# A change to a kernel

A Trainium2 kernel in raw Bass. Each change is traced through the code before it is run; then its result is given, and at the end why.

## The inputs

From the reference program:

~~~python
kernel_name = 'mk_conv_seq_d1_conv_nchw256_fca91c'
_drawn_inputs = setup_inputs
def setup_inputs(seed: int = 0):
    np.random.seed(seed)
    _w = jnp.asarray
    def _rec_inputs():
        import jax
        import jax.numpy as jnp
        _gk = jax.random.key(seed)
        x = -0.0002091 + 1 * jax.random.normal(jax.random.fold_in(_gk, 1), (32, 256, 56, 56), jnp.float32)
        return x
    x = _rec_inputs()
    def _L0_conv_setup():
        import jax, jax.numpy as jnp
        import numpy as np
        N, C, H, W = (32, 256, 56, 56)
        COUT = 256
        E = 4
        D = 64
        EPS = 1e-05
        def _batchnorm(x, scale, bias):
            m = jnp.mean(x, axis=(0, 2, 3), keepdims=True)
            v = jnp.var(x, axis=(0, 2, 3), keepdims=True)
            xn = (x - m) * jax.lax.rsqrt(v + EPS)
            return xn * scale[None, :, None, None] + bias[None, :, None, None]
        key = jax.random.key(seed)
        ks = jax.random.split(key, 8)
        x = jax.random.normal(ks[0], (N, C, H, W), dtype=jnp.float32)
        dw_w = jax.random.normal(ks[1], (C, 1, 3, 3), dtype=jnp.float32) * 0.1
        bn1_scale = jnp.ones((C,), jnp.float32)
        bn1_bias = jnp.zeros((C,), jnp.float32)
        proj_w = jax.random.normal(ks[2], (D, C), dtype=jnp.float32) * 0.05
        proj_b = jnp.zeros((D,), jnp.float32)
        prototypes = jax.random.normal(ks[3], (E, D), dtype=jnp.float32) * 0.02
        gamma = jnp.array(1.0, jnp.float32)
        expert_w = jax.random.normal(ks[4], (E, COUT, C), dtype=jnp.float32) * 0.05
        bn2_scale = jnp.ones((COUT,), jnp.float32)
        bn2_bias = jnp.zeros((COUT,), jnp.float32)
        return {'x': x, 'dw_w': dw_w, 'bn1_scale': bn1_scale, 'bn1_bias': bn1_bias, 'proj_w': proj_w, 'proj_b': proj_b, 'prototypes': prototypes, 'gamma': gamma, 'expert_w': expert_w, 'bn2_scale': bn2_scale, 'bn2_bias': bn2_bias}
    _L0_conv_all = _L0_conv_setup()
    _L0_conv_in = {k: v for k, v in _L0_conv_all.items() if k in ('dw_w', 'bn1_scale', 'bn1_bias', 'proj_w', 'proj_b', 'prototypes', 'gamma', 'expert_w', 'bn2_scale', 'bn2_bias', )}
    del _L0_conv_all
    return {
        "x": x,
        "L0_conv_dw_w": _L0_conv_in["dw_w"],
        "L0_conv_bn1_scale": _L0_conv_in["bn1_scale"],
        "L0_conv_bn1_bias": _L0_conv_in["bn1_bias"],
        "L0_conv_proj_w": _L0_conv_in["proj_w"],
        "L0_conv_proj_b": _L0_conv_in["proj_b"],
        "L0_conv_prototypes": _L0_conv_in["prototypes"],
        "L0_conv_gamma": _L0_conv_in["gamma"],
        "L0_conv_expert_w": _L0_conv_in["expert_w"],
        "L0_conv_bn2_scale": _L0_conv_in["bn2_scale"],
        "L0_conv_bn2_bias": _L0_conv_in["bn2_bias"],
    }
def setup_inputs(seed=0):
    import zlib
    import numpy as np
    out = dict(_drawn_inputs(seed))
    spreads = {'L0_conv_bn1_scale': (1.0, 0.2),
     'L0_conv_bn1_bias': (0.0, 0.1),
     'L0_conv_proj_b': (0.0, 0.676),
     'L0_conv_bn2_scale': (1.0, 0.2),
     'L0_conv_bn2_bias': (0.0, 0.1)}
    factors = {}
    for name, (base, spread) in spreads.items():
        noise = np.random.default_rng([zlib.crc32(name.encode()), seed]).standard_normal(out[name].shape)
        drawn = base * np.exp(spread * noise) if base else spread * noise
        out[name] = jnp.asarray(drawn.astype(out[name].dtype))
    for name, factor in factors.items():
        out[name] = (out[name] * factor).astype(out[name].dtype)
    return out
~~~

## The kernel

This version passes the check below. Parts that the changes do not touch are left out, as marked.

~~~python
from contextlib import ExitStack
import concourse.bass as bass
from concourse import mybir
fp32 = mybir.dt.float32
f32r = mybir.dt.float32r
ALU = mybir.AluOpType
ACT = mybir.ActivationFunctionType
AX = mybir.AxisListType
N, C, H, W = 32, 256, 56, 56
E, D, COUT = 4, 64, 256
EPS = 1e-5
P = 128
# ... lines 13 to 27 stand in the diff
SLOTS = 4
BANK = 512
BLOCKS = COUT // 32
def tap(dy, dx):
    return 3 * (dy + 1) + dx + 1
def span(d, n):
    return max(0, -d), min(n, n - d)
def wait(engine, sem, value):
    if isinstance(value, int) and value <= 0:
        return
    engine.wait_ge(sem, value)
def exists(unit):
    return not isinstance(unit, int) or unit >= 0
def build(nc, x, dw, bn1s, bn1b, projT, projb, proto, protoT, gamma, expT, bn2s, bn2b, out):
    conv = nc.dram_tensor("conv_scratch", (G, P, PIX), fp32, kind="Internal").ap()
# ... lines 43 to 53 stand in the diff
            return ctx.enter_context(nc.sbuf_tensor(name, shape, dt))
        def sem(name):
# ... lines 56 to 61 stand in the diff
        y32 = sb("y_full", [P, 2, G, CH])
        yh = sb("y_high", [P, SLOTS, G, CH], f32r)
        yl = sb("y_low", [P, SLOTS, G, CH], f32r)
        wload = yb[:, 0, 0:G * E * COUT].rearrange("p (k n) -> p k n", k=G)
        pload = yb[:, 1, 0:G * D].rearrange("p (k n) -> p k n", k=G)
# ... lines 67 to 74 left out
        logit_t = sb("logit_pixels", [P, TILES, 32])
        top = sb("top_logit", [P, TILES])
        centered = sb("centered", [P, 2, TILES, E])
        ex = sb("exps", [P, 2, TILES, E])
        total = sb("exp_sum", [P, TILES])
        inv_total = sb("exp_sum_inverse", [P, TILES])
# ... lines 81 to 92 stand in the diff
        block_mv = sb("block_mean_var", [P, BLOCKS, 2])
        block_st = sb("block_stats_out", [P, BLOCKS, 3])
        channel_st = sb("channel_stats", [P, G, 4, 3])
        bnp = sb("bn_params", [P, 4, G])
        mv = sb("mean_var", [P, G, 2])
# ... lines 98 to 104 left out
        pn2 = sb("prototype_norms", [P, 2])
        banks = [ctx.enter_context(nc.psum_tensor(f"bank{i}", [P, BANK], fp32)) for i in range(8)]
        expert_ps = [(banks[0], banks[1]), (banks[2], banks[3])]
        q_ps = banks[4]
# ... lines 109 to 118 stand in the diff
        cross_ready, q_ready = sem("q_cross_ready"), sem("q_ready")
        turned, top_ready = sem("logits_turned"), sem("top_ready")
# ... lines 121 to 127 stand in the diff
        q_done, qq_ready = sem("q_done"), sem("qq_ready")
        dist_done, logits_ready = sem("dist_done"), sem("logits_ready")
        centered_ready, exp_ready, gates_ready = sem("centered_ready"), sem("exp_ready"), sem("gates_ready")
        experts_done, mix_begun, mixed = sem("experts_done"), sem("mix_begun"), sem("mixed")
        transposed, mix_measured = sem("transposed"), sem("mix_measured")
        mix_out = [sem(f"mix_stored{i}") for i in range(SLOTS)]
        x_again = [sem(f"x_reloaded{i}") for i in range(RING)]
        mix_in = [sem(f"mix_reloaded{i}") for i in range(RING)]
# ... lines 136 to 153 stand in the diff
                sp.dma_start(qb[D:P, :], projb.rearrange("(p a) -> p a", a=1)).then_inc(params, 16)
                sp.dma_start(pload, projT.rearrange("(k p) d -> p k d", k=G)).then_inc(params, 16)
                sp.dma_start(wload, expT.rearrange("(k p) n -> p k n", k=G)).then_inc(params, 16)
                sp.wait_ge(cleared, 1)
# ... lines 158 to 183 stand in the diff
                    if not (last and j + SLOTS - 1 >= SLOTS):
                        wait(sp, y_high, c)
                        load_chunk(c + SLOTS - 1, (j + SLOTS - 1) % SLOTS)
                    sp.wait_ge(transposed, TILES * (c + 1))
                    for a in range(4):
                        sp.dma_start(mix_blocks[c, a], mo[32 * a:32 * a + 32, j // 2, :, j % 2]).then_inc(mix_out[j], 16)
            staged(sp, ITS2, body2)
# ... lines 191 to 206 stand in the diff
            for k in range(RING - 1):
                load_pair(k // G, k % G, k)
            def body3(it, last):
                for k in range(RING):
                    u = RING * it + k
                    ahead = k + RING - 1
                    slot = ahead % RING
                    sp.wait_ge(out_ready, u + 1)
                    sp.dma_start(out_units[u], yb[:, k, :]).then_inc(out_stored[k], 16)
# ... lines 216 to 224 stand in the diff
            pool.wait_ge(ident_cleared, 1)
            nc.gpsimd.affine_select(out=ident[:, :], in_=ident[:, :], compare_op=ALU.not_equal, fill=1.0, base=0,
                                    pattern=[[-1, P]], channel_multiplier=1).then_inc(ident_ready, 1)
            def body2(it, last):
                for j in range(SLOTS):
                    c = SLOTS * it + j
                    pool.wait_ge(y_high, c + 1)
                    nc.gpsimd.tensor_tensor(yl[:, j], y32[:, j % 2], yh[:, j].bitcast(fp32),
                                            ALU.subtract).then_inc(y_low, 1)
            staged(pool, ITS2, body2)
        @block.scalar
# ... lines 236 to 278 stand in the diff
                if piece == 0:
                    act.wait_ge(conv_in[j % SLOTS], 16 * (it + 1 + j // SLOTS))
                    wait(act, y_low, c - 1)
                    wait(act, experts_done, 2 * TILES * (c - SLOTS + 1))
                g = piece // 2
                y = (y32[:, j % 2], yh[:, j % SLOTS])[piece % 2]
                done = nc.scalar.activation(y[:, g].rearrange("p (t a i) -> p a t i", t=TILES, i=32),
                                            cv[:, j % SLOTS, g].rearrange("p (a t i) -> p a t i", t=TILES, i=32),
                                            ACT.Relu,
                                            scale=aff[:, 0, 0, g:g + 1], bias=aff[:, 0, 1, g:g + 1])
                if piece == 3:
                    done.then_inc(y_high, 1)
            def cross(c, j):
                act.wait_ge(q_done, c + 1)
                wait(act, q_ready, c)
                nc.scalar.activation(q_cross[:, :], q_ps[D:P, :], ACT.Identity, bias=qb[D:P, :]).then_inc(cross_ready, 1)
            def square(c, j):
                act.wait_ge(q_ready, c + 1)
                nc.scalar.activation(qq[D:P, j % 2], qq[0:D, j % 2], ACT.Square).then_inc(qq_ready, 1)
            def logits(c, j):
                act.wait_ge(dist_done, c + 1)
                wait(act, centered_ready, c - 1)
                nc.scalar.activation(logit_rows[:, j % 2], q_ps[:, 0:P], ACT.Identity,
                                     scale=gam[:, 2:3], bias=pn2[:, 1:2]).then_inc(logits_ready, 1)
            def exps(c, j):
                act.wait_ge(centered_ready, c + 1)
                wait(act, gates_ready, c - 1)
                nc.scalar.activation(ex[:, j % 2], centered[:, j % 2], ACT.Exp).then_inc(exp_ready, 1)
            def begin_mix(c, j, t):
                if t == 0:
                    act.wait_ge(gates_ready, c + 1)
                act.wait_ge(experts_done, 2 * (TILES * c + t) + 1)
                wait(act, transposed, TILES * (c - 1) + t + 1)
                nc.scalar.activation(mix[:, t], expert_ps[t % 2][0][:, 0:COUT], ACT.Copy,
                                     scale=gate[:, j % 2, t, 0:1]).then_inc(mix_begun, 1)
# ... lines 314 to 320 left out
            def body2(it, last):
                for j in range(SLOTS):
                    c = SLOTS * it + j
                    more, two_more = not (last and j + 1 >= SLOTS), not (last and j + 2 >= SLOTS)
                    begin_mix(c, j, 0)
                    if more:
# ... lines 327 to 347 stand in the diff
                for k in range(RING):
# ... lines 349 to 374 stand in the diff
                wait(pe, logits_ready, c)
                passes = [(w, y, k) for k in range(G) for w, y in ((proj_for_high, yh), (proj_for_low, yl))]
                for i, (w, y, k) in enumerate(passes):
                    done = nc.tensor.matmul(q_ps[:, :], w[:, k, :], y[:, j % SLOTS, k, :],
                                            start=i == 0, stop=i == len(passes) - 1)
                done.then_inc(q_done, 1)
            def distances(c, j):
                pe.wait_ge(qq_ready, c + 1)
                pixels = qq[:, j % 2, :].rearrange("p (t a i) -> p a t i", t=TILES, i=32)
                for a in range(4):
                    done = nc.tensor.matmul(q_ps[32 * a:32 * a + 32, 0:P], to_dist[:, :], pixels[:, a],
                                            start=True, stop=True)
                done.then_inc(dist_done, 1)
            def experts(c, j, t):
                for half in range(2):
                    if half == 0:
                        wait(pe, expert_added, (E - 2) * (TILES * c + t - 2) + 1)
                    else:
                        wait(pe, mixed, TILES * c + t - 1)
                    passes = [(y, w, k) for k in range(G) for y, w in ((yh, wh), (yh, wl), (yl, wh))]
                    for i, (y, w, k) in enumerate(passes):
                        done = nc.tensor.matmul(expert_ps[t % 2][half][:, :], y[:, j, k, t * P:(t + 1) * P],
                                                w[:, k, half * BANK:(half + 1) * BANK],
                                                start=i == 0, stop=i == len(passes) - 1)
                    done.then_inc(experts_done, 1)
# ... lines 400 to 402 left out
            def body2(it, last):
                for j in range(SLOTS):
                    c = SLOTS * it + j
                    more = not (last and j + 1 >= SLOTS)
# ... lines 407 to 416 left out
        def _(dve):
            steps = [0]
            def then(instruction):
                instruction.then_inc(setup, 1)
                steps[0] += 1
                dve.wait_ge(setup, steps[0])
# ... lines 423 to 428 stand in the diff
                                     (pload[:, :, 0:D], proj_for_high[:, :, 0:D], proj_for_high[:, :, D:2 * D])):
                then(nc.vector.tensor_copy(high, whole))
# ... lines 431 to 474 stand in the diff
                norm_steps[0] += 1
                dve.wait_ge(norm_step, norm_steps[0])
            def normalise(n):
                nc.vector.tensor_scalar(var_eps[:, :], mv[:, :, 1], EPS, None, ALU.add).then_inc(var_ready, 1)
                dve.wait_ge(root_ready, n + 1)
                step(nc.vector.reciprocal(inverse[:, :], root_of[:, :]))
                step(nc.vector.tensor_tensor(newton[:, :], inverse[:, :], inverse[:, :], ALU.mult))
                step(nc.vector.tensor_tensor(newton[:, :], newton[:, :], var_eps[:, :], ALU.mult))
                step(nc.vector.tensor_scalar(newton[:, :], newton[:, :], -0.5, 1.5, ALU.mult, ALU.add))
                step(nc.vector.tensor_tensor(inverse[:, :], inverse[:, :], newton[:, :], ALU.mult))
                step(nc.vector.tensor_tensor(aff[:, n, 0], inverse[:, :], bnp[:, 2 * n], ALU.mult))
# ... lines 486 to 494 stand in the diff
                wait(dve, dist_done, c - 1)
                nc.vector.tensor_tensor(qq[0:D, j % 2], q_ps[0:D, :], q_cross[:, :], ALU.add).then_inc(q_ready, 1)
            def turn(c, j):
                dve.wait_ge(logits_ready, c + 1)
                wait(dve, centered_ready, c)
# ... lines 500 to 510 left out
            def sum_exps(c, j):
                dve.wait_ge(exp_ready, c + 1)
                wait(dve, gates_ready, c)
                nc.vector.tensor_reduce(out=total[:, :], in_=ex[:, j % 2], axis=AX.X,
                                        op=ALU.add).then_inc(total_ready, 1)
# ... lines 516 to 518 left out
            def gates(c, j):
                dve.wait_ge(inverse_ready, c + 1)
                wait(dve, mixed, TILES * (c - 1))
                nc.vector.tensor_tensor(gate[:, j % 2], ex[:, j % 2],
                                        inv_total[:, :].unsqueeze(2).broadcast_to([P, TILES, E]),
                                        ALU.mult).then_inc(gates_ready, 1)
            def add_expert(c, j, t, e):
                if e == 1:
                    dve.wait_ge(mix_begun, TILES * c + t + 1)
                else:
                    dve.wait_ge(expert_added, (E - 2) * (TILES * c + t) + e - 1)
# ... lines 530 to 543 left out
            def measure(c, it, j, t):
# ... lines 545 to 549 left out
                done = nc.vector.bn_stats(st2[:, pair, b, :], mo[:, pair, b].rearrange("p r q -> p (r q)"))
                if t == TILES - 1:
                    done.then_inc(mix_measured, 1)
            def aggregate(it):
                dve.wait_ge(mix_measured, SLOTS * (it + 1))
                nc.vector.tensor_scalar(st2_all[:, it, :, 0], st2[:, 0, :, 0], float(SLOTS), None, ALU.mult)
                for b in range(BLOCKS):
                    done = nc.vector.bn_aggr(body_mv[:, b, :], st2[:, :, b, :])
                done.then_inc(body_aggregated, 1)
                dve.wait_ge(body_aggregated, it + 1)
                nc.vector.tensor_copy(st2_all[:, it, :, 1], body_mv[:, :, 0])
                nc.vector.tensor_scalar(st2_all[:, it, :, 2], body_mv[:, :, 1], float(SLOTS * P), None,
                                        ALU.mult).then_inc(stats2_kept, 1)
# ... lines 563 to 565 left out
            def body2(it, last):
                for j in range(SLOTS):
                    c = SLOTS * it + j
                    more = not (last and j + 1 >= SLOTS)
# ... lines 570 to 586 left out
            staged(dve, ITS2, body2)
            transpose(CHUNKS - 1, ITS2 - 1, SLOTS - 1, TILES - 1)
            for j in range(2):
                for t in range(TILES):
# ... lines 591 to 603 stand in the diff
            def body3(it, last):
                for k in range(RING):
                    dve.wait_ge(x_again[k], 16 * (it + 1))
                    dve.wait_ge(mix_in[k], 16 * (it + 1))
# ... lines 608 to 614 stand in the diff
    from concourse.bass_utils import run_bass_kernel_spmd
    arr = {k.replace("L0_conv_", ""): np.asarray(v) for k, v in inputs.items()}
    laid = {
        "x": arr["x"],
        "dw": arr["dw_w"].reshape(C, 9),
# ... lines 620 to 633 left out
~~~

## The check

Each version is built for the chip and then run in the instruction-level simulator with its race detector on. The run must end, and the outputs must be finite and agree with the reference within bounds. A version can fail by a data race, a semaphore race, a deadlock, NaN or inf, wrong values, a read of memory that it has not written, or a refusal by the build. The simulator fills memory that was never written with NaN and refuses most reads of bytes that still belong to an earlier tile.

## Change 1, to the kernel above

~~~diff
--- before.py
+++ after.py
@@ -13,15 +13,20 @@
 G = C // P
 HW = H * W
 PIX = N * HW
-UNITS = N * G
-RING = 4
+IMAGES = 2
+BLOCKS0 = P // 32
+QUARTER = HW // 4
+Q_ROWS = H // 4
+SUB_ROWS = Q_ROWS // 2
 ROWS = 8
 PARTS = H // ROWS
 TAPS = [(dy, dx) for dy in (-1, 0, 1) for dx in (-1, 0, 1)]
-PE_TAPS = [[(0, 0), (-1, 0), (1, 0)], [(0, 0), (-1, 0), (1, 0), (0, -1)]]
+PE_TAPS = [[(0, 0)], [(0, 0), (-1, 0)]]
 DVE_TAPS = [[t for t in TAPS if t not in on_pe] for on_pe in PE_TAPS]
 MAX_PE_TAPS = max(map(len, PE_TAPS))
 HALF = HW // 2
+UNITS = N * G
+RING = 4
 TILES = 4
 CH = TILES * P
 CHUNKS = PIX // CH
@@ -43,11 +48,13 @@
     mixd = nc.dram_tensor("mixed_scratch", (G, P, PIX), fp32, kind="Internal").ap()
     x_units = x.rearrange("n (g p) h w -> (n g) p (h w)", g=G)
     out_units = out.rearrange("n (g p) h w -> (n g) p (h w)", g=G)
-    conv_units = conv.rearrange("g p (n q) -> n g p q", n=N)
+    conv_images = conv.rearrange("g p (n q) -> g n p q", n=N)
+    conv_quarters = conv.rearrange("g (b c) (n a q) -> g n b a c q", c=32, n=N, a=4)
     mix_units = mixd.rearrange("g p (n q) -> n g p q", n=N)
     conv_chunks = conv.rearrange("g p (c q) -> c p g q", q=CH)
     mix_blocks = mixd.rearrange("g (h i) (c a q) -> c a i (g h) q", i=32, a=4, q=P)
-    blocks_dram = nc.dram_tensor("block_stats", (P, BLOCKS * 3), fp32, kind="Internal").ap()
+    blocks_dram = [nc.dram_tensor(f"block_stats{n}", (P, blocks * 3), fp32, kind="Internal").ap()
+                   for n, blocks in enumerate((BLOCKS0, BLOCKS))]
     ctx = ExitStack()
     with ctx:
         def sb(name, shape, dt=fp32):
@@ -56,6 +63,11 @@
             return ctx.enter_context(nc.semaphore(name))
         xb = sb("x_ring", [P, RING, HW])
         yb = sb("conv_ring", [P, RING, HW])
+        stack = xb
+        conv1, x1 = yb[:, 0:IMAGES], yb[:, IMAGES:2 * IMAGES]
+        conv0 = sb("conv_blocks", [P, BLOCKS0, QUARTER])
+        stack_w = sb("stack_weights", [P, BLOCKS0, 3, 32])
+        stack_taps = sb("stack_taps", [P, BLOCKS0, 3])
         ring = xb[:, :, :].rearrange("p r q -> p (r q)")
         cv = ring[:, 0:SLOTS * G * CH].rearrange("p (s g q) -> p s g q", s=SLOTS, g=G)
         mo = ring[:, SLOTS * G * CH:2 * SLOTS * G * CH].rearrange("p (s b r q) -> p s b r q", s=2, b=BLOCKS, r=2)
@@ -81,12 +93,16 @@
         gate = sb("gates", [P, 2, TILES, E])
         mix = sb("mix_ring", [P, TILES, COUT])
         ident = sb("identity", [P, P])
-        diag = sb("tap_diagonals", [P, G, MAX_PE_TAPS, P])
-        taps = sb("taps", [P, G, 9])
-        halves = sb("half_sums", [P, RING, 2, 2])
-        unit_sum = sb("unit_sum", [P, RING])
-        minus_mean = sb("unit_minus_mean", [P, RING])
-        st1 = sb("stats1", [P, UNITS // RING, RING, 3])
+        diag = sb("tap_diagonals", [P, MAX_PE_TAPS, P])
+        taps = sb("taps", [P, 9])
+        halves = sb("half_sums", [P, IMAGES, 2, 2])
+        image_sum = sb("image_sum", [P, IMAGES])
+        minus_mean = sb("image_minus_mean", [P, IMAGES])
+        block_sum = sb("block_sum", [P, IMAGES, BLOCKS0])
+        block_minus_mean = sb("block_minus_mean", [P, IMAGES, BLOCKS0])
+        block_squares = sb("block_squares", [P, IMAGES, BLOCKS0])
+        st0 = sb("stats_group0", [P, N // IMAGES, IMAGES, BLOCKS0, 3])
+        st1 = sb("stats_group1", [P, N // IMAGES, IMAGES, 3])
         st2 = sb("stats2_now", [P, 2, BLOCKS, 6])
         body_mv = sb("body_mean_var", [P, BLOCKS, 2])
         st2_all = sb("stats2", [P, CHUNKS // SLOTS, BLOCKS, 3])
@@ -109,10 +125,17 @@
         params = sem("params_loaded")
         ident_cleared, ident_ready = sem("ident_cleared"), sem("ident_ready")
         cleared, norms_ready, weights_ready = sem("cleared"), sem("norms_ready"), sem("weights_ready")
-        x_in = [sem(f"x_loaded{i}") for i in range(RING)]
+        stack_cleared = sem("stack_cleared")
+        stack_in = [sem(f"stack_loaded{b}") for b in range(BLOCKS0)]
+        x1_in = [sem(f"x1_loaded{m}") for m in range(IMAGES)]
+        stack_done, stack_copied = sem("stack_done"), sem("stack_copied")
+        block_summed, block_mean, block_squared = sem("block_summed"), sem("block_mean"), sem("block_squared")
+        blocks_kept = sem("blocks_kept")
+        conv0_out = [sem(f"conv0_stored{b}") for b in range(BLOCKS0)]
+        conv1_out = [sem(f"conv1_stored{m}") for m in range(IMAGES)]
         setup, norm_step = sem("setup_steps"), sem("norm_steps")
-        tap_added, mean_ready = sem("tap_added"), sem("unit_mean_ready")
-        unit_summed, stats1_kept = sem("unit_summed"), sem("stats1_kept")
+        tap_added, mean_ready = sem("tap_added"), sem("image_mean_ready")
+        image_summed, stats1_kept = sem("image_summed"), sem("stats1_kept")
         junk_written = sem("junk_written")
         body_aggregated, stats2_kept = sem("body_aggregated"), sem("stats2_kept")
         blocks_out, blocks_in, blocks_ready = sem("block_stats_stored"), sem("block_stats_loaded"), sem("block_stats_ready")
@@ -121,7 +144,6 @@
         total_ready, inverse_ready, expert_added = sem("total_ready"), sem("inverse_ready"), sem("expert_added")
         part_done, part_copied = sem("conv_part_done"), sem("conv_part_copied")
         conv_ready = sem("conv_ready")
-        conv_out = [sem(f"conv_stored{i}") for i in range(RING)]
         var_ready, root_ready, norm_ready = sem("var_ready"), sem("root_ready"), sem("norm_ready")
         conv_in = [sem(f"conv_loaded{i}") for i in range(SLOTS)]
         y_high, y_low = sem("y_high"), sem("y_low")
@@ -136,18 +158,23 @@
         summed, out_ready = sem("residual_added"), sem("out_ready")
         out_stored = [sem(f"out_stored{i}") for i in range(RING)]
         block = ctx.enter_context(nc.Block())
-        ITS1, ITS2 = UNITS // RING, CHUNKS // SLOTS
-        N_PARAM_DMAS = 14
+        ITS1, ITS2, ITS3 = N // IMAGES, CHUNKS // SLOTS, UNITS // RING
+        N_PARAM_DMAS = 17
         def staged(engine, its, body):
             body(0, False)
             body(1, False)
             with engine.Fori(2, its - 1) as it:
                 body(it, False)
             body(its - 1, True)
+        def i_bank(b, half):
+            return 2 * (b % 2) + half
         @block.sync
         def _(sp):
             with nc.allow_non_contiguous_dma(reason="small parameters, once"):
-                sp.dma_start(taps[:, :, :], dw.rearrange("(g p) t -> p g t", g=G)).then_inc(params, 16)
+                sp.dma_start(taps[:, :], dw[P:C, :]).then_inc(params, 16)
+                for d in range(3):
+                    sp.dma_start(stack_taps[32 * d:32 * d + 32],
+                                 dw[0:P, 3 * d:3 * d + 3].rearrange("(b c) t -> c b t", c=32)).then_inc(params, 16)
                 sp.dma_start(gam[:, 0:1], gamma.partition_broadcast(P)).then_inc(params, 16)
                 for i, v in enumerate((bn1s, bn1b, bn2s, bn2b)):
                     sp.dma_start(bnp[:, i, :], v.rearrange("(g p) -> p g", g=G)).then_inc(params, 16)
@@ -158,26 +185,58 @@
                 sp.dma_start(to_dist[0:D, 0:E], protoT).then_inc(params, 16)
                 for j in range(4):
                     sp.dma_start(pro[32 * j:32 * j + E, :], proto).then_inc(params, 16)
-            def load_unit(n, g, slot):
-                sp.dma_start(xb[:, slot, :], x_units[n * G + g]).then_inc(x_in[slot], 16)
-            for k in range(RING - 1):
-                load_unit(k // G, k % G, k)
+            def load_block(n, b):
+                for d in range(3):
+                    h0, h1 = span(d - 1, H)
+                    sp.dma_start(stack[32 * d:32 * d + 32, b, h0 * W:h1 * W],
+                                 x_units[n * G, 32 * b:32 * b + 32, (h0 + d - 1) * W:(h1 + d - 1) * W]
+                                 ).then_inc(stack_in[b], 16)
+            def load_group1(n, m):
+                sp.dma_start(x1[:, m, :], x_units[n * G + 1]).then_inc(x1_in[m], 16)
+            def store_group1(n, m):
+                sp.wait_ge(conv_ready, n + 1)
+                sp.dma_start(conv_images[1, n], conv1[:, m, :]).then_inc(conv1_out[m], 16)
+            for b in range(BLOCKS0):
+                load_block(0, b)
+            load_group1(0, 0)
             def body1(it, last):
-                for k in range(RING):
-                    u = RING * it + k
-                    ahead = k + RING - 1
-                    if not (last and ahead >= RING):
-                        wait(sp, conv_ready, u)
-                        load_unit(2 * it + ahead // G, ahead % G, ahead % RING)
-                    sp.wait_ge(conv_ready, u + 1)
-                    sp.dma_start(conv_units[2 * it + k // G, k % G], yb[:, k, :]).then_inc(conv_out[k], 16)
+                for m in range(IMAGES):
+                    n = IMAGES * it + m
+                    more = not (last and m + 1 >= IMAGES)
+                    for b in range(BLOCKS0):
+                        sp.wait_ge(stack_copied, 2 * (BLOCKS0 * n + b + 1))
+                        for a in range(4):
+                            sp.dma_start(conv_quarters[0, n, b, a], conv0[32 * a:32 * a + 32, b, :]
+                                         ).then_inc(conv0_out[b], 16)
+                        if more:
+                            load_block(n + 1, b)
+                    if exists(n - 1):
+                        store_group1(n - 1, (m - 1) % IMAGES)
+                    if more:
+                        load_group1(n + 1, (m + 1) % IMAGES)
             staged(sp, ITS1, body1)
-            for k in range(RING):
-                sp.wait_ge(conv_out[k], 16 * ITS1)
+            store_group1(N - 1, IMAGES - 1)
+            def blocks_to_dram(n, blocks):
+                sp.wait_ge(blocks_ready, n + 1)
+                sp.dma_start(blocks_dram[n], block_st[:, 0:blocks, :].rearrange("p b s -> p (b s)")
+                             ).then_inc(blocks_out, 16)
+            def blocks_from_dram(n, blocks):
+                sp.wait_ge(blocks_out, 16 * (n + 1))
+                with nc.allow_non_contiguous_dma(reason="small, once"):
+                    for b in range(blocks):
+                        sp.dma_start(channel_st[32 * (b % 4):32 * (b % 4) + 32, b // 4],
+                                     blocks_dram[n][:, 3 * b:3 * b + 3].rearrange("(a i) s -> i a s", a=4)
+                                     ).then_inc(blocks_in, 16)
+            blocks_to_dram(0, BLOCKS0)
+            for b in range(BLOCKS0):
+                sp.wait_ge(conv0_out[b], 64 * N)
+            for m in range(IMAGES):
+                sp.wait_ge(conv1_out[m], 16 * ITS1)
             def load_chunk(c, slot):
                 sp.dma_start(cv[:, slot], conv_chunks[c]).then_inc(conv_in[slot], 16)
             for c in range(SLOTS - 1):
                 load_chunk(c, c)
+            blocks_from_dram(0, BLOCKS0)
             def body2(it, last):
                 for j in range(SLOTS):
                     c = SLOTS * it + j
@@ -191,16 +250,8 @@
             for j in range(SLOTS):
                 sp.wait_ge(mix_out[j], 64 * ITS2)
             sp.wait_ge(mix_measured, CHUNKS)
-            sp.wait_ge(blocks_ready, 1)
-            sp.dma_start(blocks_dram, block_st[:, :, :].rearrange("p b s -> p (b s)")).then_inc(blocks_out, 16)
-            sp.wait_ge(blocks_out, 16)
-            with nc.allow_non_contiguous_dma(reason="small, once"):
-                for h in range(4):
-                    for g in range(G):
-                        b = 4 * g + h
-                        sp.dma_start(channel_st[32 * h:32 * h + 32, g],
-                                     blocks_dram[:, 3 * b:3 * b + 3].rearrange("(a i) s -> i a s", a=4)
-                                     ).then_inc(blocks_in, 16)
+            blocks_to_dram(1, BLOCKS)
+            blocks_from_dram(1, BLOCKS)
             def load_pair(n, g, slot):
                 sp.dma_start(xb[:, slot, :], x_units[n * G + g]).then_inc(x_again[slot], 16)
                 sp.dma_start(yb[:, slot, :], mix_units[n, g]).then_inc(mix_in[slot], 16)
@@ -216,9 +267,9 @@
                     if not (last and ahead >= RING):
                         wait(sp, out_stored[slot], 16 * (it + ahead // RING))
                         load_pair(2 * it + ahead // G, ahead % G, slot)
-            staged(sp, ITS1, body3)
+            staged(sp, ITS3, body3)
             for k in range(RING):
-                sp.wait_ge(out_stored[k], 16 * ITS1)
+                sp.wait_ge(out_stored[k], 16 * ITS3)
         @block.gpsimd
         def _(pool):
             nc.gpsimd.memset(ident[:, :], 0.0).then_inc(ident_cleared, 1)
@@ -236,43 +287,71 @@
         def _(act):
             act.wait_ge(params, 16 * N_PARAM_DMAS)
             nc.scalar.activation(prosq[:, :], pro[:, :], ACT.Square, accum_out=pn2[:, 0:1]).then_inc(norms_ready, 1)
+            def copy_block(n, it, m, b):
+                wait(act, conv0_out[b], 64 * n)
+                wait(act, block_squared, BLOCKS0 * (n - 1) + b + 1)
+                for s_ in range(2):
+                    i = 2 * (BLOCKS0 * n + b) + s_
+                    act.wait_ge(stack_done, i + 1)
+                    size = SUB_ROWS * W
+                    nc.scalar.activation(conv0[:, b, s_ * size:(s_ + 1) * size], banks[i_bank(b, s_)][:, 0:size],
+                                         ACT.Copy).then_inc(stack_copied, 1)
+            def measure_block(n, m, b):
+                i = BLOCKS0 * n + b
+                if b == 0:
+                    wait(act, blocks_kept, n - 1)
+                act.wait_ge(stack_copied, 2 * (i + 1))
+                wait(act, block_squared, i)
+                nc.scalar.activation(junk0, conv0[:, b, :], ACT.Identity,
+                                     accum_out=block_sum[:, m, b:b + 1]).then_inc(block_summed, 1)
+                act.wait_ge(block_summed, i + 1)
+                nc.scalar.activation(block_minus_mean[:, m, b:b + 1], block_sum[:, m, b:b + 1], ACT.Copy,
+                                     scale=-1.0 / QUARTER).then_inc(block_mean, 1)
+                act.wait_ge(block_mean, i + 1)
+                nc.scalar.activation(junk0, conv0[:, b, :], ACT.Square, bias=block_minus_mean[:, m, b:b + 1],
+                                     accum_out=block_squares[:, m, b:b + 1]).then_inc(block_squared, 1)
+            def measure_image(n, m):
+                act.wait_ge(conv_ready, n + 1)
+                wait(act, stats1_kept, n - IMAGES + 1)
+                for h in range(2):
+                    wait(act, junk_written, 4 * n + h)
+                    nc.scalar.activation(junk1, conv1[:, m, h * HALF:(h + 1) * HALF], ACT.Identity,
+                                         accum_out=halves[:, m, 0, h:h + 1]).then_inc(junk_written, 1)
+                act.wait_ge(junk_written, 4 * n + 2)
+                nc.scalar.activation(image_sum[:, m:m + 1], halves[:, m, 0, 0:1], ACT.Identity,
+                                     bias=halves[:, m, 0, 1:2]).then_inc(image_summed, 1)
+                act.wait_ge(image_summed, n + 1)
+                nc.scalar.activation(minus_mean[:, m:m + 1], image_sum[:, m:m + 1], ACT.Copy,
+                                     scale=-1.0 / HW).then_inc(mean_ready, 1)
+                act.wait_ge(mean_ready, n + 1)
+                for h in range(2):
+                    wait(act, junk_written, 4 * n + 2 + h)
+                    nc.scalar.activation(junk1, conv1[:, m, h * HALF:(h + 1) * HALF], ACT.Square,
+                                         bias=minus_mean[:, m:m + 1],
+                                         accum_out=halves[:, m, 1, h:h + 1]).then_inc(junk_written, 1)
             def body1(it, last):
-                for k in range(RING):
-                    u = RING * it + k
-                    wait(act, conv_out[k], 16 * it)
-                    wait(act, stats1_kept, u - RING + 1)
+                for m in range(IMAGES):
+                    n = IMAGES * it + m
+                    for b in range(BLOCKS0):
+                        copy_block(n, it, m, b)
+                        measure_block(n, m, b)
+                        if b == 1 and exists(n - IMAGES):
+                            measure_image(n - IMAGES, m)
+                    wait(act, conv1_out[m], 16 * it)
+                    wait(act, junk_written, 4 * (n - 1))
                     for r in range(PARTS):
-                        act.wait_ge(part_done, PARTS * u + r + 1)
-                        nc.scalar.activation(yb[:, k, r * ROWS * W:(r + 1) * ROWS * W], banks[r][:, 0:ROWS * W],
-                                             ACT.Copy).then_inc(part_copied, 1)
-                    if exists(u - 1):
-                        measure_unit(u - 1, it if k else it - 1, (k - 1) % RING)
-            def measure_unit(u, it, k):
-                act.wait_ge(conv_ready, u + 1)
-                wait(act, stats1_kept, u - RING + 1)
-                for h in range(2):
-                    wait(act, junk_written, 4 * u + h)
-                    nc.scalar.activation(junk, yb[:, k, h * HALF:(h + 1) * HALF], ACT.Identity,
-                                         accum_out=halves[:, k, 0, h:h + 1]).then_inc(junk_written, 1)
-                act.wait_ge(junk_written, 4 * u + 2)
-                nc.scalar.activation(unit_sum[:, k:k + 1], halves[:, k, 0, 0:1], ACT.Identity,
-                                     bias=halves[:, k, 0, 1:2]).then_inc(unit_summed, 1)
-                act.wait_ge(unit_summed, u + 1)
-                nc.scalar.activation(minus_mean[:, k:k + 1], unit_sum[:, k:k + 1], ACT.Copy,
-                                     scale=-1.0 / HW).then_inc(mean_ready, 1)
-                act.wait_ge(mean_ready, u + 1)
-                for h in range(2):
-                    act.wait_ge(junk_written, 4 * u + 2 + h)
-                    nc.scalar.activation(junk, yb[:, k, h * HALF:(h + 1) * HALF], ACT.Square,
-                                         bias=minus_mean[:, k:k + 1],
-                                         accum_out=halves[:, k, 1, h:h + 1]).then_inc(junk_written, 1)
-            junk = y32[:, :, :, :].rearrange("p a g q -> p (a g q)")[:, 0:HALF]
+                        act.wait_ge(part_done, PARTS * n + r + 1)
+                        nc.scalar.activation(conv1[:, m, r * ROWS * W:(r + 1) * ROWS * W],
+                                             banks[4 + r % 4][:, 0:ROWS * W], ACT.Copy).then_inc(part_copied, 1)
+            junk0 = mix[:, :, :].rearrange("p t n -> p (t n)")[:, 0:QUARTER]
+            junk1 = y32[:, :, :, :].rearrange("p a g q -> p (a g q)")[:, 0:HALF]
             act.wait_ge(weights_ready, 1)
             staged(act, ITS1, body1)
+            for m in range(IMAGES):
+                measure_image(N - IMAGES + m, m)
             def root(n):
                 act.wait_ge(var_ready, n + 1)
                 nc.scalar.activation(root_of[:, :], var_eps[:, :], ACT.Sqrt).then_inc(root_ready, 1)
-            measure_unit(UNITS - 1, ITS1 - 1, RING - 1)
             root(0)
             act.wait_ge(norm_ready, 1)
             def relu(c, it, j, piece):
@@ -327,21 +406,20 @@
                         cross(c + 1, j + 1)
                     if two_more:
                         relu(c + 2, it, j + 2, 0)
+                        relu(c + 2, it, j + 2, 1)
                     if more:
                         square(c + 1, j + 1)
                     begin_mix(c, j, 1)
                     if two_more:
-                        relu(c + 2, it, j + 2, 1)
+                        relu(c + 2, it, j + 2, 2)
                     if more:
                         logits(c + 1, j + 1)
                     begin_mix(c, j, 2)
                     if two_more:
-                        relu(c + 2, it, j + 2, 2)
+                        relu(c + 2, it, j + 2, 3)
                     if more:
                         exps(c + 1, j + 1)
                     begin_mix(c, j, 3)
-                    if two_more:
-                        relu(c + 2, it, j + 2, 3)
             staged(act, ITS2, body2)
             root(1)
             def body3(it, last):
@@ -349,26 +427,45 @@
                     act.wait_ge(summed, RING * it + k + 1)
                     nc.scalar.activation(yb[:, k, :], yb[:, k, :], ACT.Relu,
                                          bias=aff[:, 1, 1, k % G:k % G + 1]).then_inc(out_ready, 1)
-            staged(act, ITS1, body3)
+            staged(act, ITS3, body3)
         @block.tensor
         def _(pe):
             pe.wait_ge(weights_ready, 1)
+            pe.wait_ge(stack_cleared, 1)
+            def stacked(n, b, s_):
+                i = 2 * (BLOCKS0 * n + b) + s_
+                wait(pe, stack_copied, i - 3)
+                sums = banks[i_bank(b, s_)][:, 0:SUB_ROWS * W].rearrange("p (h w) -> p h w", w=W)
+                image = stack[:, b, :].rearrange("p (h w) -> p h w", w=W)
+                for d, dx in enumerate((0, -1, 1)):
+                    w0, w1 = span(dx, W)
+                    for a in range(4):
+                        h0 = a * Q_ROWS + s_ * SUB_ROWS
+                        done = nc.tensor.matmul(sums[32 * a:32 * a + 32, :, w0:w1], stack_w[:, b, dx + 1, :],
+                                                image[:, h0:h0 + SUB_ROWS, w0 + dx:w1 + dx],
+                                                start=d == 0, stop=d == 2)
+                done.then_inc(stack_done, 1)
+            def diagonal(n, m, r):
+                wait(pe, part_copied, PARTS * n + r - 3 if r >= 4 else PARTS * (n - 1) + (r + 5 if r < 3 else 4))
+                image = x1[:, m, :].rearrange("p (h w) -> p h w", w=W)
+                sums = banks[4 + r % 4][:, 0:ROWS * W].rearrange("p (h w) -> p h w", w=W)
+                for i, (dy, dx) in enumerate(PE_TAPS[m]):
+                    (h0, h1), (w0, w1) = span(dy, H), span(dx, W)
+                    h0, h1 = max(h0, r * ROWS), min(h1, (r + 1) * ROWS)
+                    done = nc.tensor.matmul(sums[:, h0 - r * ROWS:h1 - r * ROWS, w0:w1], diag[:, i, :],
+                                            image[:, h0 + dy:h1 + dy, w0 + dx:w1 + dx],
+                                            start=i == 0, stop=i == len(PE_TAPS[m]) - 1)
+                done.then_inc(part_done, 1)
             def body1(it, last):
-                for k in range(RING):
-                    u = RING * it + k
-                    pe.wait_ge(x_in[k], 16 * (it + 1))
-                    image = xb[:, k, :].rearrange("p (h w) -> p h w", w=W)
+                for m in range(IMAGES):
+                    n = IMAGES * it + m
+                    for b in range(BLOCKS0):
+                        pe.wait_ge(stack_in[b], 48 * (n + 1))
+                        for s_ in range(2):
+                            stacked(n, b, s_)
+                    pe.wait_ge(x1_in[m], 16 * (it + 1))
                     for r in range(PARTS):
-                        wait(pe, part_copied, PARTS * (u - 1) + r + 1)
-                        sums = banks[r][:, 0:ROWS * W].rearrange("p (h w) -> p h w", w=W)
-                        for i, (dy, dx) in enumerate(PE_TAPS[k % G]):
-                            (h0, h1), (w0, w1) = span(dy, H), span(dx, W)
-                            h0, h1 = max(h0, r * ROWS), min(h1, (r + 1) * ROWS)
-                            done = nc.tensor.matmul(sums[:, h0 - r * ROWS:h1 - r * ROWS, w0:w1],
-                                                    diag[:, k % G, i, :],
-                                                    image[:, h0 + dy:h1 + dy, w0 + dx:w1 + dx],
-                                                    start=i == 0, stop=i == len(PE_TAPS[k % G]) - 1)
-                        done.then_inc(part_done, 1)
+                        diagonal(n, m, r)
             staged(pe, ITS1, body1)
             def project(c, j):
                 pe.wait_ge(y_low, c + 1)
@@ -423,6 +520,9 @@
             nc.vector.memset(pro[:, :], 0.0)
             then(nc.vector.memset(to_dist[:, :], 0.0))
             nc.vector.memset(to_dist[D:P, 0:E], 1.0).then_inc(cleared, 1)
+            nc.vector.memset(stack[0:32, :, 0:W], 0.0)
+            nc.vector.memset(stack[64:96, :, HW - W:HW], 0.0)
+            nc.vector.memset(stack[96:128, :, :], 0.0).then_inc(stack_cleared, 1)
             dve.wait_ge(params, 16 * N_PARAM_DMAS)
             dve.wait_ge(ident_ready, 1)
             for whole, high, low in ((wload, wh[:, :, :], wl[:, :, :]),
@@ -431,44 +531,53 @@
                 nc.vector.tensor_tensor(low, whole, high.bitcast(fp32), ALU.subtract)
             nc.vector.memset(proj_for_low[:, :, 0:D].bitcast(fp32), 0.0)
             nc.vector.tensor_copy(proj_for_low[:, :, D:2 * D], pload[:, :, 0:D])
+            nc.vector.memset(st0[:, :, :, :, 0], float(QUARTER))
             nc.vector.memset(st1[:, :, :, 0], float(HW))
-            nc.vector.memset(block_st[:, :, 0], float(CHUNKS * P))
+            then(nc.vector.memset(stack_w[:, :, :, :], 0.0))
             nc.vector.tensor_scalar(to_dist[0:D, 0:E], to_dist[0:D, 0:E], -2.0, None, ALU.mult)
             then(nc.vector.tensor_scalar(gam[:, 1:2], gam[:, 0:1], -1.0, None, ALU.mult))
             then(nc.vector.tensor_tensor(gam[:, 2:3], gam[:, 0:1], gam[:, 1:2], ALU.min))
             dve.wait_ge(norms_ready, 1)
             nc.vector.tensor_tensor(pn2[:, 1:2], pn2[:, 0:1], gam[:, 2:3], ALU.mult)
-            for g in range(G):
-                for i, (dy, dx) in enumerate(PE_TAPS[g]):
-                    done = nc.vector.tensor_scalar(diag[:, g, i, :], ident[:, :],
-                                                   taps[:, g, tap(dy, dx):tap(dy, dx) + 1], None, ALU.mult)
+            for d in range(3):
+                own = slice(32 * d, 32 * d + 32)
+                for b in range(BLOCKS0):
+                    for dx in range(3):
+                        nc.vector.tensor_scalar(stack_w[own, b, dx, :], ident[own, own],
+                                                stack_taps[own, b, dx:dx + 1], None, ALU.mult)
+            for i, (dy, dx) in enumerate(max(PE_TAPS, key=len)):
+                done = nc.vector.tensor_scalar(diag[:, i, :], ident[:, :], taps[:, tap(dy, dx):tap(dy, dx) + 1],
+                                               None, ALU.mult)
             done.then_inc(weights_ready, 1)
             def body1(it, last):
-                for k in range(RING):
-                    u = RING * it + k
-                    dve.wait_ge(part_copied, PARTS * (u + 1))
-                    image = xb[:, k, :].rearrange("p (h w) -> p h w", w=W)
-                    sums = yb[:, k, :].rearrange("p (h w) -> p h w", w=W)
-                    between = [len(DVE_TAPS[i % G]) - 1 for i in range(RING)]
-                    for i, (dy, dx) in enumerate(DVE_TAPS[k % G]):
+                between = [len(taps_) - 1 for taps_ in DVE_TAPS]
+                for m in range(IMAGES):
+                    n = IMAGES * it + m
+                    dve.wait_ge(part_copied, PARTS * (n + 1))
+                    image = x1[:, m, :].rearrange("p (h w) -> p h w", w=W)
+                    sums = conv1[:, m, :].rearrange("p (h w) -> p h w", w=W)
+                    for i, (dy, dx) in enumerate(DVE_TAPS[m]):
                         if i:
-                            dve.wait_ge(tap_added, sum(between) * it + sum(between[:k]) + i)
+                            dve.wait_ge(tap_added, sum(between) * it + sum(between[:m]) + i)
                         (h0, h1), (w0, w1) = span(dy, H), span(dx, W)
                         onto = sums[:, h0:h1, w0:w1]
                         done = nc.vector.scalar_tensor_tensor(
                             out=onto, in0=image[:, h0 + dy:h1 + dy, w0 + dx:w1 + dx],
-                            scalar=taps[:, k % G, tap(dy, dx):tap(dy, dx) + 1], in1=onto,
-                            op0=ALU.mult, op1=ALU.add)
-                        done.then_inc(tap_added if i < between[k] else conv_ready, 1)
-                    if exists(u - 1):
-                        keep_unit(u - 1, it if k else it - 1, (k - 1) % RING)
-            def keep_unit(u, it, k):
-                dve.wait_ge(junk_written, 4 * (u + 1))
-                nc.vector.tensor_scalar(st1[:, it, k, 1:2], minus_mean[:, k:k + 1], -1.0, None, ALU.mult)
-                nc.vector.tensor_tensor(st1[:, it, k, 2:3], halves[:, k, 1, 0:1], halves[:, k, 1, 1:2],
+                            scalar=taps[:, tap(dy, dx):tap(dy, dx) + 1], in1=onto, op0=ALU.mult, op1=ALU.add)
+                        done.then_inc(tap_added if i < between[m] else conv_ready, 1)
+                    keep_blocks(n, it, m)
+                    if exists(n - IMAGES):
+                        keep_image(n - IMAGES, it - 1, m)
+            def keep_blocks(n, it, m):
+                dve.wait_ge(block_squared, BLOCKS0 * (n + 1))
+                nc.vector.tensor_scalar(st0[:, it, m, :, 1], block_minus_mean[:, m, :], -1.0, None, ALU.mult)
+                nc.vector.tensor_copy(st0[:, it, m, :, 2], block_squares[:, m, :]).then_inc(blocks_kept, 1)
+            def keep_image(n, it, m):
+                dve.wait_ge(junk_written, 4 * (n + 1))
+                nc.vector.tensor_scalar(st1[:, it, m, 1:2], minus_mean[:, m:m + 1], -1.0, None, ALU.mult)
+                nc.vector.tensor_tensor(st1[:, it, m, 2:3], halves[:, m, 1, 0:1], halves[:, m, 1, 1:2],
                                         ALU.add).then_inc(stats1_kept, 1)
             staged(dve, ITS1, body1)
-            keep_unit(UNITS - 1, ITS1 - 1, RING - 1)
             norm_steps = [0]
             def step(instruction):
                 instruction.then_inc(norm_step, 1)
@@ -486,9 +595,22 @@
                 step(nc.vector.tensor_tensor(newton[:, :], mv[:, :, 0], aff[:, n, 0], ALU.mult))
                 nc.vector.tensor_tensor(aff[:, n, 1], bnp[:, 2 * n + 1], newton[:, :],
                                         ALU.subtract).then_inc(norm_ready, 1)
-            dve.wait_ge(stats1_kept, UNITS)
-            for g in range(G):
-                step(nc.vector.bn_aggr(mv[:, g, :], st1[:, :, :, :].rearrange("p i (n g) s -> p (i n) g s", g=G)[:, :, g]))
+            def combine_blocks(stats, blocks, count):
+                for b in range(blocks):
+                    done = nc.vector.bn_aggr(block_mv[:, b, :], stats(b))
+                step(done)
+                nc.vector.memset(block_st[:, 0:blocks, 0], float(count))
+                nc.vector.tensor_copy(block_st[:, 0:blocks, 1], block_mv[:, 0:blocks, 0])
+                nc.vector.tensor_scalar(block_st[:, 0:blocks, 2], block_mv[:, 0:blocks, 1], float(count), None,
+                                        ALU.mult).then_inc(blocks_ready, 1)
+            dve.wait_ge(blocks_kept, N)
+            combine_blocks(lambda b: st0[:, :, :, b, :].rearrange("p i m s -> p (i m) s"), BLOCKS0, N * QUARTER)
+            for m in range(IMAGES):
+                keep_image(N - IMAGES + m, ITS1 - 1, m)
+            dve.wait_ge(stats1_kept, N)
+            step(nc.vector.bn_aggr(mv[:, 1, :], st1[:, :, :, :].rearrange("p i m s -> p (i m) s")))
+            dve.wait_ge(blocks_in, 16 * BLOCKS0)
+            step(nc.vector.bn_aggr(mv[:, 0, :], channel_st[:, 0]))
             normalise(0)
             def sum_q(c, j):
                 dve.wait_ge(cross_ready, c + 1)
@@ -591,13 +713,8 @@
                     measure(CHUNKS + j, ITS2, j, t)
             aggregate(ITS2 - 1)
             dve.wait_ge(stats2_kept, ITS2)
-            for b in range(BLOCKS):
-                done = nc.vector.bn_aggr(block_mv[:, b, :], st2_all[:, :, b, :])
-            step(done)
-            nc.vector.tensor_copy(block_st[:, :, 1], block_mv[:, :, 0])
-            nc.vector.tensor_scalar(block_st[:, :, 2], block_mv[:, :, 1], float(CHUNKS * P), None,
-                                    ALU.mult).then_inc(blocks_ready, 1)
-            dve.wait_ge(blocks_in, 16 * 4 * G)
+            combine_blocks(lambda b: st2_all[:, :, b, :], BLOCKS, CHUNKS * 32 * TILES)
+            dve.wait_ge(blocks_in, 16 * (BLOCKS0 + BLOCKS))
             for g in range(G):
                 step(nc.vector.bn_aggr(mv[:, g, :], channel_st[:, g]))
             normalise(1)
@@ -608,7 +725,7 @@
                     nc.vector.scalar_tensor_tensor(out=yb[:, k, :], in0=yb[:, k, :],
                                                    scalar=aff[:, 1, 0, k % G:k % G + 1], in1=xb[:, k, :],
                                                    op0=ALU.mult, op1=ALU.add).then_inc(summed, 1)
-            staged(dve, ITS1, body3)
+            staged(dve, ITS3, body3)
 def kernel(**inputs):
     import numpy as np
     import concourse.bacc as bacc
~~~

### Trace

1. Hunks in order.
- Constants: IMAGES=2, BLOCKS0=4, QUARTER=784, SUB_ROWS=7; PE_TAPS lengths 1 and 2, chosen by `m`.
- DRAM views `conv_images`, `conv_quarters`; two `blocks_dram`.
- Aliases `stack=xb`, `conv1=yb[0:2]`, `x1=yb[2:4]`; new `conv0`, `stack_w`, `stack_taps`.
- Stats tiles; smaller `diag`, `taps`, `st1`.
- New semaphores; `conv_out` dropped.
- N_PARAM_DMAS 17, ITS1=16, ITS3=16, `i_bank`.
- SP: new phase 1, block-stats round trip twice, ITS3.
- ACT: `copy_block`, `measure_block`, `measure_image`; relu pieces moved earlier.
- PE: `stacked` on banks 0-3, `diagonal` on banks 4-7.
- DVE: memsets, `stack_w`, `keep_blocks`, `keep_image`, `combine_blocks`.

2. Params: 14 before, one taps DMA kept, three `stack_taps` DMAs added: 17.

3. Is every `stack` byte written before PE reads it? d=0: span(-1)=(1,56) loads rows 1-55; `stack[0:32, :, 0:W]` zeroes row 0. d=1 loads all rows. d=2: (0,55) loads rows 0-54; `HW - W:HW` zeroes row 55. Partitions 96-127 are zeroed whole. The memset bytes are disjoint from the DMA bytes. VectorE's queue is strict FIFO, the third memset carries `stack_cleared`, and PE waits on it. Reloads never touch the zero rows.

4. Values of the stack. Row h of group d holds x row h+d-1; `dw[0:P, 3d:3d+3]` gives tap 3(dy+1)+dx+1, indexed `dx + 1` in the matmul. `stack_w` is zeroed under `then`, then filled with `ident[own, own]` times a scalar on the same partitions; `stack_taps[96:128]` is never read. Output quadrant a, half s covers rows 14a+7s onward, 392 fp32, within one bank; `conv_quarters[0,n,b,a]` has channel 32b+c, quarter a. The layouts agree.

5. Do four open groups in one bank clear each other? Starts come at d=0 for a=0..3, each M=32 at partition 32a. The Trainium skill, "PSUM — Partial Sum Buffer", states a start clears bits only for the bank and the quadrants written, and groups in different quadrants are independent. dx=0 writes all 56 columns first, so dx=±1 add onto set bits. All four matmuls use 128 rows, so they are column tiles, which may share a bank.

6. Banks 0-3: `i_bank` equals i%4. i=4 waits `stack_copied`≥1 (copy of i=0); i=130 waits 127 (copy of 126); i=255 waits 252. ACT reads after `stack_done` i+1. No bank is shared in time.

7. Banks 4-7: r=0,4 share bank 4; 1,5 bank 5; 2,6 bank 6; 3 alone has bank 7. n=0: r=4 waits 1, r=6 waits 3. n=1: r=0 waits 5 (r=4 of image 0), r=2 waits 7, r=3 waits 4. n=31, r=0: 215 = 7·30+5. Each names the previous copy out of that bank.

8. `stack` reload and `conv0`. SP waits `stack_copied` 2(4n+b+1), which follows both `stack_done` for block b, then stores `conv0[b]` and loads n+1. PE waits the full 48(n+1); the next loads are issued only after PE has consumed that wait. ACT rewrites `conv0[b]` after `conv0_out[b]` 64n and `block_squared` 4(n-1)+b+1: n=1, b=0 gives 64 and 1; n=31, b=3 gives 1984 and 124. Both readers are covered.

9. `x1` and `conv1`. `wload`/`pload` sit in yb slots 0,1, so the early loads into slots 2,3 miss them; ACT writes `conv1` after `weights_ready`. `load_group1(n+1)` replaces image n-1, after `store_group1(n-1)` waited `conv_ready` n, which follows `part_copied` and so PE's reads. ACT overwrites `conv1[m]` after `conv1_out[m]` 16·it (store of n-2) and `junk_written` 4(n-1) (n=2: 4, image 0 measured). DVE taps: lengths 8 and 7, `between`=[7,6]; it=1, m=1, i=1 waits 13+7+1=21, the count after that image's first tap. `diag[:,0]` is (0,0) for both m.

10. Statistics tiles. `measure_block` at b=0 waits `blocks_kept` n-1, the keep of image n-2 in the same slot. `junk0` is 784 of the 1024 elements of `mix`; Identity waits `block_squared` i, Square waits `block_mean`, so the writes are chained. `measure_image(n)` waits `stats1_kept` n-1. `keep_image(n-2, it-1, m)` lands in the right row; the tail keeps 30, 31 at row 15, total 32=N.

11. A cycle? ACT at image n needs `conv_ready` n-1 and `stats1_kept` n-3, both from DVE's body n-2, which needs only ACT's image n-2. It needs the store of n-2, issued in SP's body n-1 after `conv_ready` n-1. PE's x1 load for n comes right after that. Tail: `measure_image(31)` needs `stats1_kept` 30, given in DVE's body 31 by the keep of 29. `blocks_ready` 1 needs only `blocks_kept` 32. SP then issues `blocks_from_dram(0)`, giving `blocks_in` 64. Every wait points backwards.

12. Round trip. Blocks 0-3 go to `channel_st[32b:32b+32, 0]` as "i a s", channel 32b+i over four quarters, count 32·784 each. The second `combine_blocks` rewrites `block_st` after DVE passed `blocks_in` 64, which follows `blocks_out` 16. The second load into `channel_st` follows `blocks_ready` 2, after the first aggregate's `step`. Count 196·32·4 equals the old CHUNKS·P; final wait 16·12=192. `st0` strides 24 and 12 merge into (i m). The removed memset of field 0 is replaced inside `combine_blocks`.

13. Phase change. `load_chunk` overwrites xb after all `conv0_out` reach 2048 and `conv1_out` 256, so PE has finished with `stack` and the scratch is complete. Relu writes `y32` and `begin_mix` writes `mix` after `norm_ready`, which follows `stats1_kept` 32 and `blocks_kept` 32, hence the last junk writes. Phase 2 matmuls follow `y_low`, downstream of the same wait.

14. Relu reorder. Piece 0 keeps its place and holds all three waits (`conv_in`, `y_low` c-1, `experts_done`); pieces 1-3 follow it on ACT with no waits of their own, writing different bytes. `y_high` only rises earlier. The prologue lines 314-320 are left out.

15. Space: +12544 `conv0`, +1536 `stack_w`, +1536 `st0`, −3072 `diag`, about 12 KiB net. Printed large tiles are 100352+8192+32768+4096+4704 bytes, about 147 KiB; lines 67-74 are left out, so the total cannot be formed.

16. Weighing. No certain fault appears in the printed lines. The riskiest new accesses are the four interleaved groups in one bank, closed by `sums[32 * a:32 * a + 32, ...]` with `start=d == 0`, and the `x1` reload, closed by `sp.wait_ge(conv_ready, n + 1)` in `store_group1`. Remaining exposure is a build refusal over space or the many loop-indexed DMAs, then the unsynchronised but disjoint memsets beside the first loads. The forecast is a pass.

Verdict before the run: it passes the check (chance of passing: 70 in 100).

### Result

The version passed the check.

## Why change 1 passed

A near version failed with a data race:

~~~text
RaceCondition: Serialization hazard (Pool instruction with Q7 core 4 writing SBUF partitions 64-79 then Pool instruction with Q7 core 0 writing SBUF partitions 64-79): the earlier instruction is Pool instruction #5 and engine Pool is only synchronized with Pool instructions through #4 when the current instruction issues; two Q7 cores both reading, or both writing, the same 16 SBUF partitions at the same time can corrupt data and hang the Pool engine (seen on trn2 hardware). Make the Pool engine wait for the earlier instruction's completion before it issues the current one.
Earlier instruction:
[cut]
~~~

From that version to this one:

~~~diff
--- before.py
+++ after.py
@@ -274,7 +274,4 @@
         def _(pool):
             nc.gpsimd.memset(ident[:, :], 0.0).then_inc(ident_cleared, 1)
-            nc.gpsimd.memset(stack[0:32, :, 0:W], 0.0)
-            nc.gpsimd.memset(stack[64:96, :, HW - W:HW], 0.0)
-            nc.gpsimd.memset(stack[96:128, :, :], 0.0).then_inc(stack_cleared, 1)
             pool.wait_ge(ident_cleared, 1)
             nc.gpsimd.affine_select(out=ident[:, :], in_=ident[:, :], compare_op=ALU.not_equal, fill=1.0, base=0,
@@ -524,4 +521,7 @@
             then(nc.vector.memset(to_dist[:, :], 0.0))
             nc.vector.memset(to_dist[D:P, 0:E], 1.0).then_inc(cleared, 1)
+            nc.vector.memset(stack[0:32, :, 0:W], 0.0)
+            nc.vector.memset(stack[64:96, :, HW - W:HW], 0.0)
+            nc.vector.memset(stack[96:128, :, :], 0.0).then_inc(stack_cleared, 1)
             dve.wait_ge(params, 16 * N_PARAM_DMAS)
             dve.wait_ge(ident_ready, 1)
~~~

The weak place is the zero border of `stack`: three memsets on partitions 0-31, 64-95 and 96-127, one `stack_cleared` increment on the last, and `pe.wait_ge(stack_cleared, 1)` before the matmuls. This version issues them as `nc.vector.memset`, so no Pool instruction writes `stack`.

The near version issued them as `nc.gpsimd.memset`, after the `ident` memset and with no wait between them. Its message states the rule: two Q7 cores writing the same 16 partitions at once can corrupt data and hang Pool. It names core 4, then core 0, both on partitions 64-79; the part printed here, which is cut, does not name the lines. Likely the later one is `stack[64:96, :, HW - W:HW]`, served by core 0 because it starts at partition 64, and the earlier one the full-width `ident` memset, where core 4 owns 64-79.

The Trainium skill, "GPSIMD Engine Reference", agrees that consecutive Pool instructions are no barrier between cores.

The `ident` memset also stands in the passing kernel, protected by `pool.wait_ge(ident_cleared, 1)` before `affine_select`. A chip run of either version: not run.

The trace in hindsight. The forecast was right. Step 3 decided it, covering every `stack` byte and ordering the memsets before PE through `stack_cleared`; it noted VectorE but never weighed the engine as the risk, and step 16 ranked those memsets last.

Step 11's "both from DVE's body n-2" is true: `conv_ready` n-1 is raised by the last tap of image n-2, and `stats1_kept` n-3 by the keep of image n-4, both in body n-2. Its list is only short: ACT at image n also waits for `blocks_kept` n-1 in `measure_block`, which comes from body n-2 too. Step 3 leaned on FIFO queue order for completion. Steps 14 and 15 rested on left-out lines. The pass settles space, build and the disjoint memsets, in the simulator only.

To carry over. When a change adds memsets on partial partition ranges, check the engine: on GpSimd, instructions that start at different partitions can have different Q7 cores both reading, or both writing, the same 16 partitions, and then need a completion wait or an explicit drain between them even when their bytes are disjoint.
